# A change to a kernel

A Trainium2 kernel in Tile for eight cores. Each change is traced through the code before it is run; then its result is given, and at the end why.

## The inputs

From the reference program:

~~~python
kernel_name = 'mk_adj_resnorm_d2_adj_128_ddecc1'
def setup_float32(seed: int = 0):
    np.random.seed(seed)
    _w = jnp.asarray
    def _rec_inputs():
        import jax
        import jax.numpy as jnp
        _gk = jax.random.key(0)
        x = -0.0005207 + 1.001 * jax.random.normal(jax.random.fold_in(_gk, 1), (3327, 128), jnp.float32)
        _a = jax.random.bernoulli(jax.random.fold_in(_gk, 2), 0.00120228, (3327, 3327))
        _a = jnp.logical_or(_a, jnp.eye(3327, dtype=bool))
        _af = _a.astype(jnp.float32)
        _af = _af * jax.random.uniform(jax.random.fold_in(_gk, 3), (3327, 3327), jnp.float32, 0.05, 1)
        adj = _af
        return x, adj
    x, adj = _rec_inputs()
    def _L0_gnn_setup():
        import jax, jax.numpy as jnp
        import numpy as np
        N = 16384
        IN_DIM = 128
        OUT_DIM = 128
        def _message(X, A, W):
            deg = jnp.sum(A, axis=1, keepdims=True)
            A_norm = A / jnp.where(deg > 0, deg, 1.0)
            return A_norm @ X @ W
        key = jax.random.key(0)
        k1, k2, k3, k4 = jax.random.split(key, 4)
        X = jax.random.normal(k1, (N, IN_DIM), dtype=jnp.float32)
        A = jax.random.uniform(k2, (N, N), dtype=jnp.float32)
        W_in = jax.random.normal(k3, (IN_DIM, OUT_DIM), dtype=jnp.float32) / np.sqrt(IN_DIM)
        W_out = jax.random.normal(k4, (IN_DIM, OUT_DIM), dtype=jnp.float32) / np.sqrt(IN_DIM)
        return {'X': X, 'A': A, 'W_in': W_in, 'W_out': W_out}
    _L0_gnn_all = _L0_gnn_setup()
    _L0_gnn_in = {k: v for k, v in _L0_gnn_all.items() if k in ('W_in', 'W_out', )}
    del _L0_gnn_all
    def _L1_gnn_setup():
        import jax, jax.numpy as jnp
        import numpy as np
        N = 1024
        D = 128
        H = 8
        key = jax.random.key(0)
        ks = jax.random.split(key, 7)
        s = (D * H) ** (-0.5)
        return {'x': jax.random.normal(ks[0], (N, D), dtype=jnp.float32), 'spatial_encoding': jax.random.normal(ks[1], (N, N), dtype=jnp.float32), 'edge_encoding': jax.random.normal(ks[2], (N, N), dtype=jnp.float32), 'Wq': jax.random.normal(ks[3], (D * H, D), dtype=jnp.float32) * s, 'Wk': jax.random.normal(ks[4], (D * H, D), dtype=jnp.float32) * s, 'Wv': jax.random.normal(ks[5], (D * H, D), dtype=jnp.float32) * s, 'Wo': jax.random.normal(ks[6], (D, D * H), dtype=jnp.float32) * s}
    _L1_gnn_all = _L1_gnn_setup()
    _L1_gnn_in = {k: v for k, v in _L1_gnn_all.items() if k in ('Wq', 'Wk', 'Wv', 'Wo', )}
    del _L1_gnn_all
    return {
        "x": x,
        "adj": adj,
        "L0_gnn_W_in": _L0_gnn_in["W_in"],
        "L0_gnn_W_out": _L0_gnn_in["W_out"],
        "L1_gnn_Wq": _L1_gnn_in["Wq"],
        "L1_gnn_Wk": _L1_gnn_in["Wk"],
        "L1_gnn_Wv": _L1_gnn_in["Wv"],
        "L1_gnn_Wo": _L1_gnn_in["Wo"],
    }
def setup_inputs():
    return {k: jnp.asarray(v).astype(jnp.bfloat16) for k, v in setup_float32(0).items()}
~~~

## The kernel

This version passes the check below.

~~~python
from contextlib import ExitStack
import concourse.bass as bass
from concourse import mybir
from concourse.masks import make_identity
BF = mybir.dt.bfloat16
F32 = mybir.dt.float32
ACT = mybir.ActivationFunctionType
ALU = mybir.AluOpType
N = 3327
D = 128
NT = 26
RW = 416
EPS = 1e-5
SCALE = float(D) ** -0.5
GROUPS = [list(range(8))]
CHUNKS = [(0, 4), (4, 4), (8, 4), (12, 4), (16, 4), (20, 4), (24, 2)]
HR = [(0, 105), (105, 104), (209, 104), (313, 104)]
FR = [(0, 104), (104, 104), (208, 104), (312, 105)]
HEAD_ELEMS = N * 8
BASE = 1024
FLAT = 428032
def input_shard_spec():
    return {}
def kernel(tc, ins, outs):
    nc = tc.nc
    x, adj = ins["x"], ins["adj"]
    out = outs[0]
    pid = nc.partition_id()
    e0 = (pid + 7) // 8
    e7 = (pid + 1) // 8
    row0 = pid * RW
    row_extra = nc.s_assert_within(row0 - e0, 0, 2911, skip_runtime_bounds_check_because="pid is in range(8)")
    row_last = nc.s_assert_within(row0 + 415 - e7, 0, N - 1, skip_runtime_bounds_check_because="pid is in range(8)")
    col0 = nc.s_assert_within(row0 - e0 - e7, 0, N - 417, skip_runtime_bounds_check_because="pid is in range(8)")
    woff = nc.s_assert_within(e0 + e7, 0, 2, skip_runtime_bounds_check_because="pid is in range(8)")
    nxt = nc.s_assert_within(pid + 1 - e7, 0, 7, skip_runtime_bounds_check_because="pid is in range(8)")
    with ExitStack() as st:
        cst = st.enter_context(tc.tile_pool(name="cst", bufs=1))
        dram = st.enter_context(tc.tile_pool(name="dram", bufs=1, space=bass.MemoryType.DRAM))
        qd = dram.tile([FLAT], BF, name="qd")
        kd = dram.tile([FLAT], BF, name="kd")
        vd = dram.tile([FLAT], BF, name="vd")
        od = dram.tile([FLAT], BF, name="od")
        bg = [dram.tile([8, 128, NT * 16 * n], BF, name=f"bg{k}") for k, (_, n) in enumerate(CHUNKS)]
        bnd_in = dram.tile([1024], F32, name="bnd_in")
        bnd_out = dram.tile([8 * 1024], F32, name="bnd_out")
        identb = cst.tile([128, 128], BF, name="identb")
        identf = cst.tile([128, 128], F32, name="identf")
        x1f = cst.tile([105, 4, D], F32, name="x1f")
        woT = cst.tile([128, 8, D], BF, name="woT")
        wT = cst.tile([128, 3, 1024], BF, name="wT")
        xT = cst.tile([128, 417], BF, name="xT")
        mhalf = cst.tile([128, 4], F32, name="mhalf")
        mine = [cst.tile([128, NT, 16 * n], BF, name=f"mine{k}") for k, (_, n) in enumerate(CHUNKS)]
        vaug = [cst.tile([128, NT, 4, 32], BF, name=f"vaug{i}") for i in range(2)]
        kpad = cst.tile([128, NT, 4, 32], BF, name="kpad")
        qpad = cst.tile([128, NT, 4, 32], BF, name="qpad")
        kt = [cst.tile([128, NT * 128], BF, name=f"kt{i}") for i in range(2)]
        qt = [cst.tile([128, NT * 128], BF, name=f"qt{i}") for i in range(2)]
        head = ExitStack()
        hp = head.enter_context(tc.tile_pool(name="hp", bufs=1))
        hps = head.enter_context(tc.tile_pool(name="hps", bufs=1, space=bass.MemoryType.PSUM))
        xs = hp.tile([128, NT, D + 1], BF, name="xs")
        ar = [hp.tile([105, NT * 128], BF, name=f"ar{a}") for a in range(4)]
        aw = hp.tile([128, NT, 418], BF, name="aw")
        xr = hp.tile([105, 4, D], BF, name="xr")
        w0 = hp.tile([128, 2, D], BF, name="w0")
        wnat = hp.tile([128, 3, 8, D], BF, name="wnat")
        wonat = hp.tile([128, 1024], BF, name="wonat")
        warm = hp.tile([128, 512], BF, name="warm")
        onesb = hp.tile([128, 128], BF, name="onesb")
        onec = hp.tile([128, 1], BF, name="onec")
        cmax = hp.tile([105, 4], F32, name="cmax")
        cb = hp.tile([128, 417], BF, name="cb")
        xst = kpad[:].rearrange("p t r h -> p t (r h)")
        nc.sync.dma_start(out=xst[0:127, :, :], in_=x[0:3302, :].rearrange("(p t) c -> p t c", t=NT))
        nc.sync.dma_start(out=xst[127:128, 0:25, :], in_=x[3302:3327, :].rearrange("(p t) c -> p t c", t=25))
        for i, nm in enumerate(("L1_gnn_Wq", "L1_gnn_Wk")):
            nc.sync.dma_start(out=wnat[:, i, :, :], in_=ins[nm][:, :].rearrange("(p b) c -> p b c", b=8))
        nc.scalar.dma_start(out=w0[:, 0, :], in_=ins["L0_gnn_W_in"][:, :])
        nc.scalar.dma_start(out=w0[:, 1, :], in_=ins["L0_gnn_W_out"][:, :])
        nc.vector.memset(warm[:], 0.0)
        for a in range(4):
            nc.vector.memset(ar[a][:, N:N + 1], -30000.0)
        nc.vector.memset(aw[:, :, 417:418], 0.0)
        nc.vector.memset(aw[:, NT - 1, :], 0.0)
        nc.vector.memset(xs[:, 0:NT - 1, D:D + 1], 1.0)
        nc.vector.memset(xs[:, NT - 1, :], 0.0)
        nc.vector.memset(onesb[:], 1.0)
        nc.vector.memset(onec[:], 1.0)
        nc.vector.memset(mhalf[:], -0.5)
        make_identity(nc, identb[:])
        nc.gpsimd.affine_select(out=xs[:, NT - 1, D:D + 1], in_=onec[:], compare_op=ALU.is_ge, fill=0.0, base=126,
                                pattern=[[0, 1]], channel_multiplier=-1)
        nc.sync.dma_start(out=ar[0][0:1, 0:N], in_=adj[bass.ds(row_extra, 1), :])
        nc.sync.dma_start(out=ar[0][1:105, 0:N], in_=adj[bass.ds(row0, 104), :])
        nc.sync.dma_start(out=ar[1][0:104, 0:N], in_=adj[bass.ds(row0 + 104, 104), :])
        nc.sync.dma_start(out=ar[2][0:104, 0:N], in_=adj[bass.ds(row0 + 208, 104), :])
        nc.sync.dma_start(out=ar[3][0:103, 0:N], in_=adj[bass.ds(row0 + 312, 103), :])
        nc.sync.dma_start(out=ar[3][103:104, 0:N], in_=adj[bass.ds(row_last, 1), :])
        nc.sync.dma_start(out=aw[127:128, 0:25, 0:417], in_=adj[3302:3327, bass.ds(col0, 417)].rearrange("(p t) c -> p t c", p=1))
        for t0, t1 in ((0, 7), (7, 14), (14, 20), (20, 26)):
            nc.sync.dma_start(out=aw[0:127, t0:t1, 0:417],
                              in_=adj[0:3302, bass.ds(col0, 417)].rearrange("(p t) c -> p t c", t=NT)[:, t0:t1, :])
        nc.sync.dma_start(out=xr[0:1, 0, :], in_=x[bass.ds(row_extra, 1), :])
        nc.sync.dma_start(out=xr[1:105, 0, :], in_=x[bass.ds(row0, 104), :])
        nc.sync.dma_start(out=xr[0:104, 1, :], in_=x[bass.ds(row0 + 104, 104), :])
        nc.sync.dma_start(out=xr[0:104, 2, :], in_=x[bass.ds(row0 + 208, 104), :])
        nc.sync.dma_start(out=xr[0:103, 3, :], in_=x[bass.ds(row0 + 312, 103), :])
        nc.sync.dma_start(out=xr[103:104, 3, :], in_=x[bass.ds(row_last, 1), :])
        nc.sync.dma_start(out=wnat[:, 2, :, :], in_=ins["L1_gnn_Wv"][:, :].rearrange("(p b) c -> p b c", b=8))
        nc.sync.dma_start(out=wonat[:], in_=ins["L1_gnn_Wo"][:, :])
        nc.gpsimd.memset(vaug[0][:], 0.0)
        nc.gpsimd.memset(vaug[0][:, :, :, 8:9], 1.0)
        nc.gpsimd.memset(qpad[:], 0.0)
        py0 = hps.tile([108, D + 1], F32, name="py")
        pyb = hps.tile([108, 3, D + 1], F32, name="pyb")
        wps = hps.tile([128, 512], F32, name="mm")
        pw0 = hps.tile([108, D + 1], F32, name="pw0")
        pwb = hps.tile([108, 3, D + 1], F32, name="pwb")
        for i in range(20):
            nc.tensor.matmul(wps[:], lhsT=warm[:, 0:128], rhs=warm[:], start=True, stop=True)
        at = hp.tile([128, NT, 417], BF, name="at")
        yi = hp.tile([128, 417], BF, name="yi")
        yo_w = hp.tile([128, 418], BF, name="yo_w")
        yo = hp.tile([128, 417], BF, name="yo")
        z = hp.tile([105, 4, D], F32, name="z")
        mv = hp.tile([105, 4, 2], F32, name="mv")
        ve = hp.tile([105, 4], F32, name="ve")
        rstd = hp.tile([105, 4], F32, name="rstd")
        x1b = hp.tile([105, 4, D], BF, name="x1b")
        x1h = hp.tile([105, 4, D], F32, name="x1h")
        nc.gpsimd.memset(mv[:], 1.0)
        nc.vector.tensor_copy(out=xs[:, 0:NT - 1, 0:D], in_=xst[:, 0:NT - 1, :])
        nc.vector.tensor_copy(out=xs[0:127, NT - 1, 0:D], in_=xst[0:127, NT - 1, :])
        def wt_transpose(i):
            pt = hps.tile([128, 1024], BF, name="tr", bufs=3)
            for b in range(8):
                nc.tensor.transpose(pt[:, b * 128:(b + 1) * 128], wnat[:, i, b, :], identb[:])
            nc.scalar.copy(out=wT[:, i, :].rearrange("c (j h) -> c h j", h=8), in_=pt[:].rearrange("c (h j) -> c h j", h=8))
        nc.gpsimd.memset(kpad[:], 0.0)
        def inv_deg(ps, n):
            m = hp.tile([108, 3, 2], F32, name="dm", bufs=4)
            nc.vector.tensor_scalar(out=m[:, 0:n, 0:1], in0=ps[:, 0:n, D:D + 1], scalar1=0.0, scalar2=None, op0=ALU.is_le)
            nc.vector.scalar_tensor_tensor(out=m[:, 0:n, 1:2], in0=ps[:, 0:n, D:D + 1], scalar=0.0, in1=m[:, 0:n, 0:1], op0=ALU.max, op1=ALU.add)
            nc.vector.reciprocal(m[:, 0:n, 1:2], m[:, 0:n, 1:2])
            return m
        def scaled(ps, i, m, eng):
            yn = hp.tile([108, D], BF, name="yn", bufs=8)
            if eng is nc.scalar:
                nc.scalar.mul(yn[:], ps[:, i, 0:D], m[:, i, 1:2])
            else:
                nc.vector.tensor_scalar(out=yn[:], in0=ps[:, i, 0:D], scalar1=m[:, i, 1:2], scalar2=None, op0=ALU.mult)
            return yn
        def at_block(a, dve=()):
            l0, R = HR[a]
            for gi, (t0, tn) in enumerate(((0, 9), (9, 9), (18, 8))):
                pt = hps.tile([128, 9, 106], BF, name="tr", bufs=3)
                for t in range(tn):
                    nc.tensor.transpose(pt[:, t, 0:R], ar[a][0:R, bass.ds(t0 + t, 128, step=NT)], identb[0:R, 0:R])
                if gi in dve:
                    nc.vector.tensor_copy(out=at[:, t0:t0 + tn, l0:l0 + R], in_=pt[:, 0:tn, 0:R])
                else:
                    nc.scalar.copy(out=at[:, t0:t0 + tn, l0:l0 + R], in_=pt[:, 0:tn, 0:R])
        def in_block(a, ts=range(NT)):
            l0, R = HR[a]
            dst = py0[0:R, :] if a == 0 else pyb[0:R, a - 1, :]
            for t in ts:
                nc.tensor.matmul(dst, lhsT=at[:, t, l0:l0 + R], rhs=xs[:, t, :], start=(t == 0), stop=(t == NT - 1))
        def in_flip(a, yn):
            l0, R = HR[a]
            pt = hps.tile([128, 9, 106], BF, name="tr", bufs=3)
            nc.tensor.transpose(pt[:, 0, 0:R], yn[0:R, :], identb[0:R, 0:R])
            nc.vector.tensor_copy(out=yi[:, l0:l0 + R], in_=pt[:, 0, 0:R])
        def c_bcast(a):
            l0, R = HR[a]
            dg = hp.tile([105, 105], BF, name="dg", bufs=2)
            nc.scalar.mul(dg[0:R, 0:R], identb[0:R, 0:R], cmax[0:R, a:a + 1])
            pt = hps.tile([128, 512], F32, name="mm")
            nc.tensor.matmul(pt[:, 0:R], lhsT=onesb[0:R, :], rhs=dg[0:R, 0:R], start=True, stop=True)
            nc.scalar.copy(out=cb[:, l0:l0 + R], in_=pt[:, 0:R])
        def row_max(a):
            R = HR[a][1]
            m5 = mine[5][:].rearrange("p a b -> p (a b)")
            m4 = mine[4][:].rearrange("p a b -> p (a b)")
            fold = [m5[0:R, 0:1664], m4[0:R, 0:832], m4[0:R, 832:1248], m4[0:R, 1248:1456]]
            src = ar[a][0:R, :]
            w = 3328
            for dst in fold:
                w //= 2
                nc.vector.tensor_tensor(out=dst, in0=src[:, 0:w], in1=src[:, w:2 * w], op=ALU.max)
                src = dst
            nc.vector.tensor_reduce(out=cmax[0:R, a:a + 1], in_=src, op=ALU.max, axis=mybir.AxisListType.X)
        def shift_block(a, eng):
            l0, R = HR[a]
            eng.tensor_tensor(out=at[:, :, l0:l0 + R], in0=at[:, :, l0:l0 + R],
                              in1=cb[:, l0:l0 + R].unsqueeze(1).broadcast_to((128, NT, R)), op=ALU.subtract)
        FW = [(0, 108), (108, 104), (212, 103), (315, 103)]
        def out_block(i, ts):
            l0, R = FW[i]
            for t in ts:
                nc.tensor.matmul(pw0[0:R, :] if i == 0 else pwb[0:R, i - 1, :], lhsT=aw[:, t, l0:l0 + R], rhs=xs[:, t, :], start=(t == 0), stop=(t == NT - 1))
        def out_flip(i, yn):
            l0, R = FW[i]
            pt = hps.tile([128, 9, 110], BF, name="tr", bufs=3)
            nc.tensor.transpose(pt[:, 0, 0:R], yn[0:R, :], identb[0:R, 0:R])
            nc.vector.tensor_copy(out=yo_w[:, l0:l0 + R], in_=pt[:, 0, 0:R])
        def ln_stats(f):
            l0, R = HR[f]
            pz = hps.tile([128, 512], F32, name="tr", bufs=3)
            nc.tensor.matmul(pz[0:R, 0:D], lhsT=yi[:, l0:l0 + R], rhs=w0[:, 0, :], start=True, stop=False)
            nc.tensor.matmul(pz[0:R, 0:D], lhsT=yo[:, l0:l0 + R], rhs=w0[:, 1, :], start=False, stop=True)
            nc.vector.tensor_tensor(out=z[0:R, f, :], in0=pz[0:R, 0:D], in1=xr[0:R, f, :], op=ALU.add)
            bs = hp.tile([105, 6], F32, name="bs", bufs=2)
            nc.vector.bn_stats(out=bs[0:R, :], in_=z[0:R, f, :])
            nc.vector.bn_aggr(out=mv[0:R, f, :], in_=bs[0:R, :])
        def ln_rstd(f0, f1):
            nc.vector.tensor_scalar(out=ve[:, f0:f1], in0=mv[:, f0:f1, 1], scalar1=EPS, scalar2=None, op0=ALU.add)
            nc.gpsimd.tensor_tensor(out=rstd[:, f0:f1], in0=ve[:, f0:f1], in1=mhalf[0:105, f0:f1], op=ALU.pow)
        def ln_apply(f):
            l0, R = HR[f]
            nc.vector.tensor_scalar(out=x1b[0:R, f, :], in0=z[0:R, f, :], scalar1=mv[0:R, f, 0:1], scalar2=rstd[0:R, f:f + 1],
                                    op0=ALU.subtract, op1=ALU.mult)
            pt = hps.tile([128, 1024], BF, name="tr", bufs=3)
            nc.tensor.transpose(pt[:, 0:R], x1b[0:R, f, :], identb[0:R, 0:R])
            nc.vector.tensor_copy(out=xT[:, l0:l0 + R], in_=pt[:, 0:R])
        def make_mine(k):
            c0, n = CHUNKS[k]
            nc.scalar.activation(out=mine[k][:].rearrange("p a (t b) -> p a t b", b=16),
                                 in_=at[:, :, 1:417].rearrange("p a (b t) -> p a t b", t=NT)[:, :, c0:c0 + n, :], func=ACT.Exp, scale=2.0)
        def qkv_dma(f, i, sb):
            l0, R = HR[f]
            dst = (qd, kd, vd)[i]
            nc.sync.dma_start(out=dst[bass.ds(pid * 128 + l0 * 1024, R * 1024)].rearrange("(p f) -> p f", f=1024), in_=sb[0:R, :])
        def dview(t, hg, parts, p0, elems):
            return bass.AP(t[:].tensor, t[:].offset + BASE + HEAD_ELEMS * 4 * hg + 208 * p0, [[208, parts], [HEAD_ELEMS, 4], [1, elems]])
        def qkv_first(i, eng=None):
            l0, R = HR[0]
            sb = hp.tile([105, 1024], BF, name="qkvsb", bufs=3)
            for h in range(2):
                pz = hps.tile([128, 512], F32, name=("mm", "py")[h])
                nc.tensor.matmul(pz[0:R, :], lhsT=xT[:, l0:l0 + R], rhs=wT[:, i, h * 512:(h + 1) * 512], start=True, stop=True)
                if eng is None:
                    nc.vector.tensor_copy(out=sb[0:R, h * 512:(h + 1) * 512], in_=pz[0:R, :])
                else:
                    nc.scalar.copy(out=sb[0:R, h * 512:(h + 1) * 512], in_=pz[0:R, :])
            qkv_dma(0, i, sb)
        mk3 = cst.tile([1, 2], BF, name="mk3")
        kvc = [cst.tile([128, 4, 208], BF, name=f"kvc{i}") for i in range(3)]
        def fill_v(hg):
            nc.gpsimd.tensor_copy(out=vaug[hg % 2][:, :, :, 0:8].rearrange("p t r h -> p r t h"),
                                  in_=kvc[2][:].rearrange("p r (t h) -> p r t h", h=8))
        def load_kqv(hg):
            for i, src in enumerate((kd, qd, vd)):
                nc.sync.dma_start(out=kvc[i][:], in_=dview(src, hg, 128, 0, 208))
            eng = nc.vector if hg == 0 else nc.gpsimd
            for t0, t1 in ((0, 4), (4, NT)) if hg == 0 else ((0, NT),):
                for dst, src in ((kpad, kvc[0]), (qpad, kvc[1])):
                    eng.tensor_copy(out=dst[:, t0:t1, :, 0:8].rearrange("p t r h -> p r t h"),
                                    in_=src[:].rearrange("p r (t h) -> p r t h", h=8)[:, :, t0:t1, :])
            m = nc.gpsimd.tensor_copy(out=mk3[0:1, 0:1], in_=kvc[1][0:1, 0, 0:1]) if hg == 0 else None
            if hg > 0:
                fill_v(hg)
            return m
        def transpose_kq(hg, is_q, t0, pool=None):
            src = qpad if is_q else kpad
            n = min(4, NT - t0)
            pt = hps.tile([128, 1024], BF, name="tr", bufs=3) if pool else ps.tile([128, 1024], BF, name="acc")
            for t in range(n):
                nc.tensor.transpose(pt[:, t * 128:(t + 1) * 128], src[:, t0 + t, :, :].rearrange("p r h -> p (r h)"), identb[:])
            if is_q:
                nc.vector.tensor_copy(
                    out=qt[hg % 2][:, t0 * 128:(t0 + n) * 128].rearrange("p (r t b) -> p t r b", r=8, t=n),
                    in_=pt[:, 0:n * 128].rearrange("p (t r b) -> p t r b", t=n, r=8))
            else:
                nc.vector.tensor_copy(out=kt[hg % 2][:, t0 * 128:(t0 + n) * 128], in_=pt[:, 0:n * 128])
        order = tc.manual_schedule(engines={mybir.EngineType.PE, mybir.EngineType.DVE, mybir.EngineType.Activation, mybir.EngineType.Pool})
        order.__enter__()
        p0 = py0[:].unsqueeze(1)
        q0 = pw0[:].unsqueeze(1)
        nc.vector.memset(py0[96:108, :], 0.0)
        nc.vector.memset(pyb[96:108, :, :], 0.0)
        nc.vector.memset(pw0[96:108, :], 0.0)
        nc.vector.memset(pwb[96:108, :, :], 0.0)
        wt_transpose(0)
        row_max(0)
        at_block(0, (2,))
        row_max(1)
        at_block(1, (2,))
        c_bcast(0)
        in_block(0)
        shift_block(0, nc.gpsimd)
        row_max(2)
        at_block(2, (2,))
        c_bcast(1)
        in_block(1)
        shift_block(1, nc.gpsimd)
        row_max(3)
        at_block(3, (2,))
        c_bcast(2)
        in_block(2)
        yin0 = scaled(p0, 0, inv_deg(p0, 1), nc.scalar)
        wt_transpose(1)
        out_block(0, range(0, 26))
        shift_block(2, nc.vector)
        c_bcast(3)
        yn0 = scaled(q0, 0, inv_deg(q0, 1), nc.vector)
        in_flip(0, yin0)
        in_block(3, range(0, 13))
        out_flip(0, yn0)
        nc.vector.tensor_copy(out=yo[:, 1:105], in_=yo_w[:, bass.ds(woff, 104)])
        nc.vector.tensor_copy(out=yo[:, 0:1], in_=yo_w[:, bass.ds(e7, 1)])
        in_block(3, range(13, 26))
        ln_stats(0)
        ln_rstd(0, 1)
        shift_block(3, nc.vector)
        wt_transpose(2)
        out_block(1, range(0, 26))
        ln_apply(0)
        for k in range(5):
            make_mine(k)
        qkv_first(1)
        qkv_first(0)
        out_block(2, range(0, 26))
        out_block(3, range(0, 26))
        qkv_first(2, nc.scalar)
        for k in range(5, 7):
            make_mine(k)
        min_ = inv_deg(pyb, 3)
        yins = [scaled(pyb, i, min_, nc.vector) for i in range(3)]
        for i in range(1, 4):
            in_flip(i, yins[i - 1])
        mout = inv_deg(pwb, 3)
        yns = [scaled(pwb, i, mout, nc.vector) for i in range(3)]
        for i in range(1, 4):
            out_flip(i, yns[i - 1])
        nc.vector.tensor_copy(out=yo[:, 105:417], in_=yo_w[:, bass.ds(woff + 104, 312)])
        for f in range(1, 4):
            ln_stats(f)
        ln_rstd(1, 4)
        pt = hps.tile([128, 1024], BF, name="tr", bufs=3)
        for b in range(8):
            nc.tensor.transpose(pt[:, b * 128:(b + 1) * 128], wonat[:, b * 128:(b + 1) * 128], identb[:])
        nc.scalar.copy(out=woT[:], in_=pt[:].rearrange("p (b c) -> p b c", b=8))
        last = load_kqv(0)
        transpose_kq(0, False, 0, hps)
        transpose_kq(0, True, 0, hps)
        for f in range(1, 4):
            ln_apply(f)
        for f, (l0, R) in enumerate(HR):
            nc.gpsimd.tensor_scalar(out=x1h[0:R, f, :], in0=z[0:R, f, :], scalar1=mv[0:R, f, 0:1], scalar2=rstd[0:R, f:f + 1],
                                    op0=ALU.subtract, op1=ALU.mult)
        order.__exit__(None, None, None)
        nc.gpsimd.memset(vaug[1][:], 0.0)
        nc.gpsimd.memset(vaug[1][:, :, :, 8:9], 1.0)
        nc.gpsimd.dma_start(out=od[0:512].unsqueeze(0), in_=warm[0:1, :])
        nc.gpsimd.dma_start(out=od[512:1024].unsqueeze(0), in_=warm[0:1, :])
        nc.gpsimd.dma_start(out=od[FLAT - 1152:FLAT - 640].unsqueeze(0), in_=warm[0:1, :])
        nc.gpsimd.dma_start(out=od[FLAT - 640:FLAT - 128].unsqueeze(0), in_=warm[0:1, :])
        make_identity(nc, identf[:])
        for f, (l0, R) in enumerate(FR):
            done = 0
            while done < R:
                li = l0 + done
                hf = [i for i, (a0, ra) in enumerate(HR) if a0 <= li < a0 + ra][0]
                hp0 = li - HR[hf][0]
                n = min(R - done, HR[hf][1] - hp0)
                nc.sync.dma_start(out=x1f[done:done + n, f, :], in_=x1h[hp0:hp0 + n, hf, :])
                done += n
        head.close()
        main = ExitStack()
        mp = main.enter_context(tc.tile_pool(name="mp", bufs=1, reuse_waits="tile"))
        ps = main.enter_context(tc.tile_pool(name="ps", bufs=2, space=bass.MemoryType.PSUM, reuse_waits="tile"))
        qsb = {}
        def qkv_task(f, i, h):
            l0, R = HR[f]
            if h == 0:
                qsb[(f, i)] = mp.tile([105, 1024], BF, name="qkvsb", bufs=2)
            sb = qsb[(f, i)]
            pz = ps.tile([128, 512], F32, name="acc")
            nc.tensor.matmul(pz[0:R, :], lhsT=xT[:, l0:l0 + R], rhs=wT[:, i, h * 512:(h + 1) * 512], start=True, stop=True)
            nc.vector.tensor_copy(out=sb[0:R, h * 512:(h + 1) * 512], in_=pz[0:R, :])
            if h == 1:
                qkv_dma(f, i, sb)
        tasks = []
        urgent = []
        slots = []
        for hg in range(4):
            for k in range(7):
                if k < 6:
                    for t in range(NT):
                        for r in range(4):
                            slots.append((hg, k, t, r))
                else:
                    for t in range(0, NT, 2):
                        for r in range(4):
                            slots.append((hg, k, t, r))
        bch = {}
        accs = {}
        ops = {}
        def get_b(hg, k):
            if (hg, k) not in bch:
                w = 16 * CHUNKS[k][1]
                b = mp.tile([128, 8, NT * w], BF, name="bch", bufs=2, padded_shape=None) if False else mp.tile([128, 8, NT * 64], BF, name="bch", bufs=2)
                for r in range(0, 8, 2):
                    nc.sync.dma_start(out=b[:, r:r + 2, 0:NT * w], in_=bg[k][r:r + 2, :, :].rearrange("r p f -> p r f"))
                bch[(hg, k)] = b[:, :, 0:NT * w].rearrange("p r (t c) -> p r t c", c=w)
            return bch[(hg, k)]
        def final_rows(f):
            l0, R = FR[f]
            env = {}
            def f1():
                orow = mp.tile([105, 1024], BF, name="orow")
                nc.sync.dma_start(out=orow[0:R, :], in_=od[bass.ds(pid * 128 + l0 * 1024, R * 1024)].rearrange("(p f) -> p f", f=1024))
                env["orow"] = orow
            def f2():
                orow = env["orow"]
                pt = ps.tile([128, 8, 128], BF, name="acc")
                for b in range(8):
                    nc.tensor.transpose(pt[:, b, 0:R], orow[0:R, b * 128:(b + 1) * 128], identb[0:R, 0:R])
                oT = mp.tile([128, 8, 105], BF, name="oT")
                nc.vector.tensor_copy(out=oT[:, :, 0:R], in_=pt[:, :, 0:R])
                env["oT"] = oT
            def f3():
                oT = env["oT"]
                pp = ps.tile([128, 512], F32, name="acc")
                for b in range(8):
                    nc.tensor.matmul(pp[0:R, 0:D], lhsT=oT[:, b, 0:R], rhs=woT[:, b, :], start=(b == 0), stop=(b == 7))
                z2 = mp.tile([105, D], F32, name="z2")
                nc.vector.tensor_tensor(out=z2[0:R, :], in0=pp[0:R, 0:D], in1=x1f[0:R, f, :], op=ALU.add)
                if f == 0:
                    b0 = mp.tile([1, 1024], F32, name="b0")
                    nc.vector.memset(b0[:], 0.0)
                    nc.vector.tensor_copy(out=b0[0:1, 0:D], in_=pp[0:1, 0:D])
                    nc.sync.dma_start(out=bnd_in[:].unsqueeze(0), in_=b0[:])
                    with tc.collective(replica_groups=GROUPS, shared_outs=[bnd_out[:]], sems=1) as cc:
                        inc = cc.remote_dma_broadcast_einops(bnd_out[:], bnd_in[:], remote_sem=cc.sems[0], repeat="R c -> S (R c)")
                        cc.wait_inc(cc.sems[0], inc, acquire=[bnd_out[:]])
                if f == 3:
                    nc.vector.tensor_tensor(out=z2[0:R, :], in0=z2[0:R, :], in1=nb[0:R, :], op=ALU.add)
                env["z2"] = z2
            def f4():
                z2 = env["z2"]
                bs = mp.tile([105, 6], F32, name="bs2")
                mv2 = mp.tile([105, 2], F32, name="mv2")
                ve2 = mp.tile([105, 1], F32, name="ve2")
                rs2 = mp.tile([105, 1], F32, name="rs2")
                nc.vector.bn_stats(out=bs[0:R, :], in_=z2[0:R, :])
                nc.vector.bn_aggr(out=mv2[0:R, :], in_=bs[0:R, :])
                nc.vector.tensor_scalar(out=ve2[0:R, :], in0=mv2[0:R, 1:2], scalar1=EPS, scalar2=None, op0=ALU.add)
                nc.gpsimd.tensor_tensor(out=rs2[0:R, :], in0=ve2[0:R, :], in1=mhalf[0:R, 0:1], op=ALU.pow)
                y = mp.tile([128, D], BF, name="y", bufs=2)
                nc.gpsimd.memset(y[:], 0.0)
                nc.vector.tensor_scalar(out=y[0:R, :], in0=z2[0:R, :], scalar1=mv2[0:R, 0:1], scalar2=rs2[0:R, :], op0=ALU.subtract, op1=ALU.mult)
                ev = mp.tile([128, 8, D], BF, name="ev", bufs=2)
                with tc.collective(replica_groups=GROUPS, shared_outs=[ev[:]], sems=1) as cc:
                    inc = cc.remote_dma_broadcast_einops(ev[:], y[:], remote_sem=cc.sems[0], repeat="R p f -> S p R f")
                    cc.wait_inc(cc.sems[0], inc, acquire=[ev[:]])
                for s in range(8):
                    lo = 1 if f == 0 else 0
                    hi = R - 1 if (f == 3 and s == 7) else R
                    g0 = RW * s - 1 + l0 + lo
                    eng = nc.scalar if (f == 3 and s % 2 == 1) else nc.sync
                    eng.dma_start(out=out[g0:g0 + hi - lo, :], in_=ev[lo:hi, s, :])
            return [f1, f2, f3, f4]
        nb = mp.tile([105, D], F32, name="nb")
        nc.gpsimd.memset(nb[:], 0.0)
        def load_nb():
            nc.sync.dma_start(out=nb[104:105, :], in_=bnd_out[bass.ds(nxt * 1024, D)].unsqueeze(0))
        def finish_chunk(hg, k):
            c0, n = CHUNKS[k]
            w = 128 * n
            acc = accs.pop((hg, k))
            if hg not in ops:
                ops[hg] = mp.tile([128, 4, NT, 8], BF, name="op", bufs=2)
            op = ops[hg]
            oa = mp.tile([128, 512], F32, name="oa")
            nc.vector.tensor_copy(out=oa[:, 0:w].rearrange("p (t r b) -> p r t b", t=n, r=8),
                                  in_=acc[:, 0:w].rearrange("p (r t b) -> p r t b", r=8, t=n))
            def t1():
                pt = ps.tile([128, 4, 4, 32], F32, name="acc")
                for tt in range(n):
                    nc.tensor.transpose(pt[:, tt, :, :].rearrange("p r h -> p (r h)"), oa[:, tt * 128:(tt + 1) * 128], identf[:])
                rc = mp.tile([128, 4, 4, 1], F32, name="rc")
                nc.vector.reciprocal(rc[:, 0:n], pt[:, 0:n, :, 8:9])
                nc.vector.tensor_tensor(out=op[:, :, c0:c0 + n, :].rearrange("p r t h -> p t r h"), in0=pt[:, 0:n, :, 0:8],
                                        in1=rc[:, 0:n].broadcast_to((128, n, 4, 8)), op=ALU.mult)
                if k == 6:
                    nc.sync.dma_start(out=dview(od, hg, 127, 0, 208), in_=op[0:127].rearrange("p r t h -> p r (t h)"))
                    nc.sync.dma_start(out=dview(od, hg, 1, 127, 200), in_=op[127:128, :, 0:25, :].rearrange("p r t h -> p r (t h)"))
            urgent.append(t1)
            if k == 6:
                urgent.extend(final_rows(hg))
                if hg == 1:
                    urgent.append(load_nb)
        bch0 = mp.tile([128, 8, NT * 64], BF, name="bch", bufs=2)
        bch[(0, 0)] = bch0[:].rearrange("p r (t c) -> p r t c", c=64)
        with tc.issue_after(last.ins):
            with tc.collective(replica_groups=GROUPS, shared_outs=[bch0[:]], sems=1) as cc:
                inc = cc.remote_dma_broadcast_einops(
                    bch0[:], mine[0][:].rearrange("p t c -> p (t c)"), remote_sem=cc.sems[0], repeat="R p f -> S p R f")
                cc.wait_inc(cc.sems[0], inc, acquire=[bch0[:]])
        fill_v(0)
        def store_piece0():
            for r in range(0, 8, 2):
                nc.sync.dma_start(out=bg[0][r:r + 2, :, :].rearrange("r p f -> p r f"), in_=bch0[:, r:r + 2, :])
        mk = mp.tile([1, 8], F32, name="mk")
        def marked(i, fn):
            nc.vector.memset(mk[0:1, i:i + 1], 0.0)
            m = nc.gpsimd.tensor_copy(out=mk2[0:1, i:i + 1], in_=mk[0:1, i:i + 1])
            with tc.issue_after(m.ins):
                fn()
        mk2 = mp.tile([1, 8], F32, name="mk2")
        def send_piece(k):
            with tc.collective(replica_groups=GROUPS, shared_outs=[bg[k][:]], sems=1) as cc:
                inc = cc.remote_dma_broadcast_einops(
                    bg[k][:], mine[k][:].rearrange("p t c -> p (t c)"), remote_sem=cc.sems[0], repeat="R p f -> S R p f")
                cc.wait_inc(cc.sems[0], inc, acquire=[bg[k][:]])
        for t0 in range(4, NT, 4):
            tasks.append(lambda t0=t0: transpose_kq(0, False, t0))
        for t0 in range(4, NT, 4):
            tasks.append(lambda t0=t0: transpose_kq(0, True, t0))
        for f in (1, 2, 3):
            for i in (1, 0, 2):
                for h in range(2):
                    tasks.append(lambda f=f, i=i, h=h: qkv_task(f, i, h))
        def queue_hg(hg):
            tasks.append(lambda: load_kqv(hg))
            for is_q in (False, True):
                for t0 in range(0, NT, 4):
                    tasks.append(lambda is_q=is_q, t0=t0: transpose_kq(hg, is_q, t0))
        queue_hg(1)
        ns = len(slots)
        nu = (ns + 2) // 3
        nq = ns // 4
        first_unit = {}
        for i, (hg, k, t, r) in enumerate(slots):
            first_unit.setdefault((hg, k), i // 3)
        ets = {}
        state = {"m": 0, "p": 0}
        def et_of(s):
            return ets[s // 12], s % 12
        def qk_unit(u):
            us = slots[3 * u:3 * u + 3]
            if (3 * u) % 12 == 0:
                ets[3 * u // 12] = mp.tile([128, 12, 512], BF, name="et", bufs=3)
            et, o = et_of(3 * u)
            sc = ps.tile([128, 3, 512], F32, name="sc")
            for i, (hg, k, t, r) in enumerate(us):
                c0, n = CHUNKS[k]
                w = 128 * n
                for j in range(512 // w):
                    nc.tensor.matmul(sc[:, i, j * w:(j + 1) * w],
                                     lhsT=kt[hg % 2][32 * r:32 * r + 8, (t + j) * 128:(t + j + 1) * 128],
                                     rhs=qt[hg % 2][32 * r:32 * r + 8, c0 * 128:c0 * 128 + w], start=True, stop=True)
            nc.scalar.activation(out=et[:, o:o + len(us), :], in_=sc[:, 0:len(us), :], func=ACT.Exp, scale=SCALE)
        def mult_quad(q):
            hg, k, t, _ = slots[4 * q]
            et, o = et_of(4 * q)
            c0, n = CHUNKS[k]
            w = 128 * n
            b = get_b(hg, k)
            for j in range(512 // w):
                e = et[:, o:o + 4, j * w:(j + 1) * w].rearrange("p h (r c) -> p h r c", r=8)
                bb = b[:, :, t + j, :].unsqueeze(1).broadcast_to((128, 4, 8, 16 * n))
                nc.vector.tensor_tensor(out=e, in0=e, in1=bb, op=ALU.mult)
        def pv_quad(q):
            hg, k, t, _ = slots[4 * q]
            et, o = et_of(4 * q)
            c0, n = CHUNKS[k]
            w = 128 * n
            if t == 0:
                accs[(hg, k)] = ps.tile([128, 512], F32, name="acc")
            for j in range(512 // w):
                for r in range(4):
                    nc.tensor.matmul(accs[(hg, k)][32 * r:32 * r + 32, 0:w], lhsT=vaug[hg % 2][:, t + j, r, :],
                                     rhs=et[:, o + r, j * w:(j + 1) * w], start=(t + j == 0), stop=(t + j == NT - 1),
                                     skip_group_check=True)
            if t + 512 // w == NT:
                finish_chunk(hg, k)
                if k == 0 and hg in (1, 2):
                    queue_hg(hg + 1)
                return True
            return False
        nexttask = 0
        sends = (11, 44, 78, 112, 146, 180)
        with tc.manual_schedule(engines={mybir.EngineType.PE, mybir.EngineType.DVE, mybir.EngineType.Activation}):
            for u in range(nu + 8):
                if u < nu:
                    qk_unit(u)
                if u == 24:
                    store_piece0()
                if u in sends:
                    k = sends.index(u) + 1
                    marked(k, lambda: send_piece(k))
                nxt_u = u + 20
                if nxt_u < nu:
                    hgk = slots[3 * nxt_u][0:2]
                    if first_unit[hgk] <= nxt_u - 0 and u > 20:
                        get_b(*hgk)
                while u >= 8 and state["m"] < nq and (4 * state["m"] + 3) // 3 <= u:
                    mult_quad(state["m"])
                    state["m"] += 1
                lag = 8 if u < 20 else (5 if u < nu - 8 else 2)
                while state["p"] < nq and (4 * state["p"] + 3) // 3 <= u - lag:
                    if pv_quad(state["p"]):
                        nexttask = max(nexttask, u + 3)
                    state["p"] += 1
                if u >= nexttask and (urgent or tasks) and u < nu:
                    (urgent or tasks).pop(0)()
                    nexttask = u + (1 if u < 3 else 3)
        while urgent or tasks:
            (urgent or tasks).pop(0)()
        main.close()
~~~

## The check

Each version is built for the chip and then run in the instruction-level simulator with its race detector on. The run must end, and the outputs must be finite and agree with the reference within bounds. A version can fail by a data race, a semaphore race, a deadlock, NaN or inf, wrong values, a read of memory that it has not written, or a refusal by the build. The simulator fills memory that was never written with NaN and refuses most reads of bytes that still belong to an earlier tile. Tile gives a tile its slot at its first write; tiles of one tag take their slots in the order in which the code first writes them, while other ready work may be reordered; a deadlock over slots is found when the kernel is built.

## Change 1, to the kernel above

~~~diff
--- before.py
+++ after.py
@@ -19,6 +19,7 @@
 HEAD_ELEMS = N * 8
 BASE = 1024
 FLAT = 428032
+SAFE = (30.0 / (1.02 * D * SCALE)) ** 2
 def input_shard_spec():
     return {}
 def kernel(tc, ins, outs):
@@ -40,7 +41,7 @@
         qd = dram.tile([FLAT], BF, name="qd")
         kd = dram.tile([FLAT], BF, name="kd")
         vd = dram.tile([FLAT], BF, name="vd")
-        od = dram.tile([FLAT], BF, name="od")
+        od = dram.tile([2 * FLAT], BF, name="od")
         bg = [dram.tile([8, 128, NT * 16 * n], BF, name=f"bg{k}") for k, (_, n) in enumerate(CHUNKS)]
         bnd_in = dram.tile([1024], F32, name="bnd_in")
         bnd_out = dram.tile([8 * 1024], F32, name="bnd_out")
@@ -48,10 +49,14 @@
         identf = cst.tile([128, 128], F32, name="identf")
         x1f = cst.tile([105, 4, D], F32, name="x1f")
         woT = cst.tile([128, 8, D], BF, name="woT")
-        wT = cst.tile([128, 3, 1024], BF, name="wT")
+        wTb = cst.tile([128, NT * 128], BF, name="wTb")
+        wT = wTb[:, 0:3072].rearrange("p (a b) -> p a b", a=3)
         xT = cst.tile([128, 417], BF, name="xT")
         mhalf = cst.tile([128, 4], F32, name="mhalf")
-        mine = [cst.tile([128, NT, 16 * n], BF, name=f"mine{k}") for k, (_, n) in enumerate(CHUNKS)]
+        mineb = cst.tile([128, NT * 416], BF, name="mineb")
+        mine = [mineb[:, NT * 16 * c0:NT * 16 * (c0 + n)].rearrange("p (t c) -> p t c", t=NT) for c0, n in CHUNKS]
+        wsq = cst.tile([128, 2], F32, name="wsq")
+        unsafe = cst.tile([1, 1], mybir.dt.int32, name="unsafe")
         vaug = [cst.tile([128, NT, 4, 32], BF, name=f"vaug{i}") for i in range(2)]
         kpad = cst.tile([128, NT, 4, 32], BF, name="kpad")
         qpad = cst.tile([128, NT, 4, 32], BF, name="qpad")
@@ -181,8 +186,8 @@
             nc.scalar.copy(out=cb[:, l0:l0 + R], in_=pt[:, 0:R])
         def row_max(a):
             R = HR[a][1]
-            m5 = mine[5][:].rearrange("p a b -> p (a b)")
-            m4 = mine[4][:].rearrange("p a b -> p (a b)")
+            m5 = mine[5].rearrange("p a b -> p (a b)")
+            m4 = mine[4].rearrange("p a b -> p (a b)")
             fold = [m5[0:R, 0:1664], m4[0:R, 0:832], m4[0:R, 832:1248], m4[0:R, 1248:1456]]
             src = ar[a][0:R, :]
             w = 3328
@@ -226,7 +231,7 @@
             nc.vector.tensor_copy(out=xT[:, l0:l0 + R], in_=pt[:, 0:R])
         def make_mine(k):
             c0, n = CHUNKS[k]
-            nc.scalar.activation(out=mine[k][:].rearrange("p a (t b) -> p a t b", b=16),
+            nc.scalar.activation(out=mine[k].rearrange("p a (t b) -> p a t b", b=16),
                                  in_=at[:, :, 1:417].rearrange("p a (b t) -> p a t b", t=NT)[:, :, c0:c0 + n, :], func=ACT.Exp, scale=2.0)
         def qkv_dma(f, i, sb):
             l0, R = HR[f]
@@ -282,6 +287,9 @@
         nc.vector.memset(pyb[96:108, :, :], 0.0)
         nc.vector.memset(pw0[96:108, :], 0.0)
         nc.vector.memset(pwb[96:108, :, :], 0.0)
+        sq = hp.tile([128, 1024], F32, name="sq")
+        for i in range(2):
+            nc.scalar.activation(out=sq[:], in_=wnat[:, i, :, :].rearrange("p a b -> p (a b)"), func=ACT.Square, accum_out=wsq[:, i:i + 1])
         wt_transpose(0)
         row_max(0)
         at_block(0, (2,))
@@ -371,6 +379,77 @@
         main = ExitStack()
         mp = main.enter_context(tc.tile_pool(name="mp", bufs=1, reuse_waits="tile"))
         ps = main.enter_context(tc.tile_pool(name="ps", bufs=2, space=bass.MemoryType.PSUM, reuse_waits="tile"))
+        flag = {}
+        def weigh():
+            pt = ps.tile([128, 512], F32, name="acc")
+            for i in range(2):
+                nc.tensor.transpose(pt[0:1, i * 128:(i + 1) * 128], wsq[:, i:i + 1], identf[:])
+            wm = mp.tile([1, 3], F32, name="wm")
+            nc.vector.tensor_reduce(out=wm[0:1, 0:2], in_=pt[0:1, 0:256].rearrange("p (a b) -> p a b", a=2), op=ALU.max, axis=mybir.AxisListType.X)
+            nc.vector.tensor_tensor(out=wm[0:1, 2:3], in0=wm[0:1, 0:1], in1=wm[0:1, 1:2], op=ALU.mult)
+            nc.vector.tensor_scalar(out=wm[0:1, 0:1], in0=wm[0:1, 2:3], scalar1=SAFE, scalar2=None, op0=ALU.is_le)
+            nc.vector.tensor_scalar(out=unsafe[:], in0=wm[0:1, 0:1], scalar1=-1.0, scalar2=1.0, op0=ALU.mult, op1=ALU.add)
+        def exact_softmax():
+            sf = mineb[:, 0:2 * NT * 128].bitcast(F32)
+            ab = mineb[:, 2 * NT * 128:3 * NT * 128]
+            kT = wTb
+            kst = mp.tile([128, 208], BF, name="x_k")
+            vst = mp.tile([128, 208], BF, name="x_v")
+            qst = mp.tile([128, 8], BF, name="x_q")
+            qT = mp.tile([8, 128], BF, name="x_qT")
+            eT = mp.tile([128, 128], BF, name="x_eT", bufs=2)
+            sm = mp.tile([128, 4], F32, name="x_sm")
+            ob = mp.tile([128, 8], BF, name="x_o")
+            zr = mp.tile([1, 1024], BF, name="x_z")
+            nc.vector.memset(zr[:], 0.0)
+            nc.sync.dma_start(out=od[FLAT:FLAT + 1024].unsqueeze(0), in_=zr[:])
+            nc.sync.dma_start(out=od[2 * FLAT - 1152:2 * FLAT - 128].unsqueeze(0), in_=zr[:])
+            with tc.For_i(0, 16, 1) as h:
+                base = h * HEAD_ELEMS + BASE
+                nc.sync.dma_start(out=kst[:], in_=kd[bass.ds(base, 128 * 208)].rearrange("(p f) -> p f", f=208))
+                nc.sync.dma_start(out=vst[:], in_=vd[bass.ds(base, 128 * 208)].rearrange("(p f) -> p f", f=208))
+                for t0 in range(0, NT, 8):
+                    n = min(8, NT - t0)
+                    pt = ps.tile([128, 1024], BF, name="acc")
+                    for t in range(n):
+                        nc.tensor.transpose(pt[0:8, t * 128:(t + 1) * 128], kst[:, (t0 + t) * 8:(t0 + t + 1) * 8], identb[:])
+                    nc.vector.tensor_copy(out=kT[0:8, t0 * 128:(t0 + n) * 128], in_=pt[0:8, 0:n * 128])
+                with tc.For_i(0, NT, 1) as nt:
+                    n0 = nc.s_assert_within(nt * 128 - nt // 25, 0, N - 128, skip_runtime_bounds_check_because="nt is in range(26)")
+                    nc.sync.dma_start(out=qst[:], in_=qd[bass.ds(base + n0 * 8, 1024)].rearrange("(p f) -> p f", f=8))
+                    nc.vector.memset(ab[:, N:N + 1], -30000.0)
+                    nc.sync.dma_start(out=ab[:, 0:N], in_=adj[bass.ds(n0, 128), :])
+                    pt = ps.tile([128, 1024], BF, name="acc")
+                    nc.tensor.transpose(pt[0:8, 0:128], qst[:], identb[:])
+                    nc.vector.tensor_copy(out=qT[:], in_=pt[0:8, 0:128])
+                    av = ab.rearrange("n (p t) -> n t p", t=NT)
+                    for c0 in range(0, 7, 3):
+                        sc = ps.tile([128, 3, 512], F32, name="sc")
+                        for c in range(c0, min(c0 + 3, 7)):
+                            w = 512 if c < 6 else 256
+                            nc.tensor.matmul(sc[:, c - c0, 0:w], lhsT=qT[:], rhs=kT[0:8, c * 512:c * 512 + w], start=True, stop=True)
+                            nc.vector.scalar_tensor_tensor(
+                                out=sf[:, c * 512:c * 512 + w].rearrange("n (t p) -> n t p", p=128),
+                                in0=sc[:, c - c0, 0:w].rearrange("n (t p) -> n t p", p=128), scalar=0.5 * SCALE,
+                                in1=av[:, 4 * c:4 * c + w // 128, :], op0=ALU.mult, op1=ALU.add)
+                    nc.vector.tensor_reduce(out=sm[:, 0:1], in_=sf, op=ALU.max, axis=mybir.AxisListType.X)
+                    nc.vector.tensor_scalar(out=sm[:, 1:2], in0=sm[:, 0:1], scalar1=-2.0, scalar2=None, op0=ALU.mult)
+                    nc.scalar.activation(out=ab, in_=sf, func=ACT.Exp, scale=2.0, bias=sm[:, 1:2], accum_out=sm[:, 2:3])
+                    po = ps.tile([128, 512], F32, name="acc")
+                    for t in range(NT):
+                        pt = ps.tile([128, 3072], BF, name="sc")
+                        nc.tensor.transpose(pt[:, 0:128], ab[:, t * 128:(t + 1) * 128], identb[:])
+                        eT = mp.tile([128, 128], BF, name="x_eT", bufs=2)
+                        nc.vector.tensor_copy(out=eT[:], in_=pt[:, 0:128])
+                        nc.tensor.matmul(po[:, 0:8], lhsT=eT[:], rhs=vst[:, t * 8:(t + 1) * 8], start=(t == 0), stop=(t == NT - 1))
+                    nc.vector.reciprocal(sm[:, 3:4], sm[:, 2:3])
+                    nc.vector.tensor_scalar(out=ob[:], in0=po[:, 0:8], scalar1=sm[:, 3:4], scalar2=None, op0=ALU.mult)
+                    nc.sync.dma_start(out=od[bass.ds(FLAT + base + n0 * 8, 1024)].rearrange("(p f) -> p f", f=8), in_=ob[:])
+        def guard():
+            flag["v"] = nc.values_load(unsafe[0:1, 0:1], min_val=0, max_val=1,
+                                       skip_runtime_bounds_check_because="unsafe is one minus a comparison result")
+            with tc.If(flag["v"] > 0):
+                exact_softmax()
         qsb = {}
         def qkv_task(f, i, h):
             l0, R = HR[f]
@@ -411,7 +490,7 @@
             env = {}
             def f1():
                 orow = mp.tile([105, 1024], BF, name="orow")
-                nc.sync.dma_start(out=orow[0:R, :], in_=od[bass.ds(pid * 128 + l0 * 1024, R * 1024)].rearrange("(p f) -> p f", f=1024))
+                nc.sync.dma_start(out=orow[0:R, :], in_=od[bass.ds(pid * 128 + flag["v"] * FLAT + l0 * 1024, R * 1024)].rearrange("(p f) -> p f", f=1024))
                 env["orow"] = orow
             def f2():
                 orow = env["orow"]
@@ -498,7 +577,7 @@
         with tc.issue_after(last.ins):
             with tc.collective(replica_groups=GROUPS, shared_outs=[bch0[:]], sems=1) as cc:
                 inc = cc.remote_dma_broadcast_einops(
-                    bch0[:], mine[0][:].rearrange("p t c -> p (t c)"), remote_sem=cc.sems[0], repeat="R p f -> S p R f")
+                    bch0[:], mine[0].rearrange("p t c -> p (t c)"), remote_sem=cc.sems[0], repeat="R p f -> S p R f")
                 cc.wait_inc(cc.sems[0], inc, acquire=[bch0[:]])
         fill_v(0)
         def store_piece0():
@@ -514,12 +593,13 @@
         def send_piece(k):
             with tc.collective(replica_groups=GROUPS, shared_outs=[bg[k][:]], sems=1) as cc:
                 inc = cc.remote_dma_broadcast_einops(
-                    bg[k][:], mine[k][:].rearrange("p t c -> p (t c)"), remote_sem=cc.sems[0], repeat="R p f -> S R p f")
+                    bg[k][:], mine[k].rearrange("p t c -> p (t c)"), remote_sem=cc.sems[0], repeat="R p f -> S R p f")
                 cc.wait_inc(cc.sems[0], inc, acquire=[bg[k][:]])
         for t0 in range(4, NT, 4):
             tasks.append(lambda t0=t0: transpose_kq(0, False, t0))
         for t0 in range(4, NT, 4):
             tasks.append(lambda t0=t0: transpose_kq(0, True, t0))
+        tasks.append(weigh)
         for f in (1, 2, 3):
             for i in (1, 0, 2):
                 for h in range(2):
@@ -588,6 +668,8 @@
             for u in range(nu + 8):
                 if u < nu:
                     qk_unit(u)
+                if u == 205:
+                    guard()
                 if u == 24:
                     store_piece0()
                 if u in sends:
~~~

### Trace

1. Hunks in order.
 - Constant `SAFE`.
 - `od` grows to `2 * FLAT` elements.
 - `wT` becomes a view of `wTb` (3328 columns), and the seven `mine` tiles become views of `mineb`. `wsq` and `unsafe` are new.
 - `row_max` and `make_mine` drop `[:]`.
 - Two `Square` activations with `accum_out=wsq`, using the new hp tile `sq`.
 - New `weigh`, `exact_softmax` and `guard`, with tags `acc`, `sc`, `wm`, `x_*`.
 - `f1` reads `od` at `flag["v"] * FLAT`.
 - The sends use the views.
 - `weigh` is queued as a task, and `guard()` runs at `u == 205`.

2. Views. `mineb` has 26·416 = 10816 columns. Piece k spans 416·c0 to 416·(c0+n): piece 0 is 0–1664, piece 4 is 6656–8320, piece 5 is 8320–9984, piece 6 is 9984–10816. The folds use 1664 columns of piece 5 and 1456 of piece 4, as before. `make_mine` later overwrites both with 1664 columns each, and the reads of the folds precede it on the same tracked bytes. `wT` is the first 3072 columns of `wTb`, indexed as before. Closed.

3. Space, cst with 32-byte padding: 256+512+2048+2048+6656+864+32+21632+32+32+13312+6656+6656+13312+13312+32+4992 = 92384. For mp: qkvsb 4096, bch 53248, orow 2048, oT 1696, z2 512, b0 4096, the four LN smalls 128, y 512, ev 4096, nb 512, op 3328, oa 2048, rc 64, et 36864, mk and mk2 64, wm 32, x_k and x_v 832, x_q 32, x_qT 256, x_eT 512, x_sm and x_o 64, x_z 2048: 117088. The total is 209472. The Trainium skill's SBUF page gives about 208 KiB usable, so about 3,400 bytes remain. The head phase has `sq` at 4096 and comes to about 201 KB. Both fit.

4. PSUM: hps is unchanged at 8 banks. In ps, `acc` is 2 banks and `sc` 2×3. The new `sc` form `[128, 3072]` BF is 6144 bytes, three banks, the same size. Closed.

5. `Square`: input `wnat[:, i]`, 1024 bf16, written by the first sync DMAs; out `sq` F32; accumulator `wsq[:, i]`. Both columns of `wsq` are written before `weigh`, which is emitted in the second scheduled block. Legal on ScalarE.

6. `weigh`: `wsq[:, i:i+1]` is [128,1] F32 and `identf` is [128,128], giving a [1,128] output at `pt[0:1, ...]`, 256 columns in one bank. The second transpose cannot lose the first's data, because clearing flags does not touch bytes. The reduce maps [1,2,128] to [1,2]; the rest are one-partition VectorE operations. `unsafe` becomes 1 − comparison as int32.

7. What value does the flag take? Each partition sums 1024 squares of values scaled by 1/32, so about 1; the maximum product is perhaps 1.5. `SAFE` is (30/(1.02·11.31))² ≈ 6.76. The comparison is 1 and `unsafe` is 0 on every core. The branch is built but not entered, and `f1` reads the first half of `od`, as the old code did.

8. Is `flag["v"]` set before `f1` uses it? Head group 0 has 676 slots, about 225.3 units. With lag 5 its last quad comes near u = 230, and only then does `urgent.extend(final_rows(hg))` run. `guard()` is at 205. Is `weigh` emitted before 205? It is the 13th task; with one task per three units and a few `t1` delays, it lands around u = 30–50. Closed.

9. Do the buffers that the branch overwrites still have readers to come? `wTb`: the eighteen `qkv_task`s are task numbers 14 to 31, done near u = 100. `mineb`: the last send is u = 180, printed before the guard, and reads only `mine[6]`, which the branch does not write; the sends before it are earlier accesses that Tile orders. `kd`, `qd` and `vd` are fully written by `qkv_first` and the same tasks. Closed.

10. Slots inside the branch. At u = 205, pv has reached about unit 200, slot 600; chunk (0,5) covers slots 520–623, so its accumulator holds one `acc` slot across the `If`. Does the branch then need two at once? The four `pt` tiles for `kT` are each written, copied and finished. In the inner loop `pt` ends at the `qT` copy, before `po` is first written. One `acc` slot suffices. `sc` from `qk_unit(205)` ends at its activation; inside, each `sc` tile is drained by VectorE before the one two later. `x_eT` is allocated once without a write, then in the loop with two slots; the unwritten one takes none. No cycle appears.

11. Bounds in the branch. h = 0: base 1024. h = 15: base 400264, and `kd` read to 426888 of 428032. Written data reaches at least 427008 (pid 0) and starts at most at 896 (pid 7). nt = 0: n0 = 0; nt = 12: 1536; nt = 25: 3200 − 1 = 3199 = N − 128. The output ends at 428032 + 400264 + 25592 + 1024 = 854912 of 856064. `f1` ends at most at 896 + 428032 + 427008 = 855936. Closed.

12. Shapes in the branch. `sf` is 6656 bf16 columns viewed as 3328 F32; `ab` is columns 6656–9984. The chunks write 6·512 + 256 = 3328. Column N of `ab` holds −30000, matching key p = 127, t = 25. The matmuls of `qT` with `kT` contract over 8 partitions from base 0, and 512 F32 is one bank. `scalar_tensor_tensor` has one PSUM input only. Legal.

13. Is control flow inside the manual block a hang? The `If` is a discrete unit for the scheduler, so engines place it between units 205 and 206. The condition is the same on all cores and nothing collective lies inside. The printed lines show no wait inside the branch that a skipped branch would owe to later code beyond what Tile itself emits. Builder treatment of nested loops under `manual_schedule` is not visible here.

14. Is `od` read unordered? `f1`'s dynamic range covers both halves, so it overlaps the `t1` stores and the zero DMAs; Tile orders them. The zero rows at both ends of the first half remain at unchanged indices.

15. Weighing: no fault is certain. The riskiest new access is the branch's overwrite of `mineb` and `wTb`, closed by the order of sends (last at 180) and tasks before `if u == 205:`, and by a flag of 0. What is left is the builder's handling of the nested branch and a margin of about 3,400 bytes. The version is expected to pass.

Verdict before the run: it passes the check (chance of passing: 70 in 100).

### Result

The version deadlocked.

~~~text
concourse.bass_interp.DeadlockException: Deadlock detected!
Tile y_8642 (needed by I-8643, InstMemset from kernel.py::532) is waiting for a slot of tag 'y' (without tag= or offset=, a tile's tag is its name) of pool 'mp' (bufs=2); all of that tag's slots are held by y_3861, y_6251.
Tile bch_3317 (needed by I-3318, InstDMACopy from kernel.py::485) is waiting for a slot of tag 'bch' (without tag= or offset=, a tile's tag is its name) of pool 'mp' (bufs=2); all of that tag's slots are held by bch_2583, bch_2914.
Tile acc_3105 (needed by I-3079, BassTileConditionalBlock from kernel.py::451) is waiting for a slot of tag 'acc' (without tag= or offset=, a tile's tag is its name) of pool 'ps' (bufs=2); only 1 of that tag's slots is held (by acc_2817), but this control-flow block can't start until as many are free as its body uses.
If the tiles on a line above must be live at the same time, raise bufs= for their tag or give some of them another tag.
Core 0, ins I-3311, InstTensorTensor from kernel.py::646 deadlocked waiting for instruction I-3079, BassTileConditionalBlock from kernel.py::451 to start in instruction I-3311
Core 0, ins I-3313, InstMatmult from kernel.py::633 deadlocked waiting for instruction I-3079, BassTileConditionalBlock from kernel.py::451 to start in instruction I-3313
Core 0, ins I-3313, InstMatmult from kernel.py::633 deadlocked waiting for instruction I-3304, InstMatmult from kernel.py::441 to start in instruction I-3313
Core 0, ins I-3314, InstMatmult from kernel.py::633 deadlocked waiting for instruction I-3313, InstMatmult from kernel.py::633 to start in instruction I-3314
Core 0, ins I-3314, InstMatmult from kernel.py::633 deadlocked waiting for instruction I-3304, InstMatmult from kernel.py::441 to start in instruction I-3314
Core 0, ins I-3315, InstMatmult from kernel.py::633 deadlocked waiting for instruction I-3313, InstMatmult from kernel.py::633 to start in instruction I-3315
[cut]
~~~

## Trying a fix

The message's third line is the root: the conditional block I-3079 (line 451, `with tc.If(flag["v"] > 0):`) wants more free `acc` slots than remain beside acc_2817, so its body counts for both. Chunk (0,5) covers slots 520-623 and its accumulator, likely acc_2817, lives until quad 155. With lag 5 that quad is issued at u = 212, while `guard()` is issued at u = 205. PE and VectorE keep program order, so I-3311 and I-3313 wait for the block and the block waits for what follows them. The `bch` and `y` lines are likely consequences; the message is cut. Step 10 counted one live tile, but the body's `acc` tiles take both slots. The added `pt` and `po` tiles with `name="acc"` set it off. The repair here leaves `acc` out of the body. PSUM is full at eight banks, and both `sc` slots drain before the block, so all three places use `sc`; moving the guard would need a gap between accumulators.

~~~diff
--- before.py
+++ after.py
@@ -411,5 +411,5 @@
                 for t0 in range(0, NT, 8):
                     n = min(8, NT - t0)
-                    pt = ps.tile([128, 1024], BF, name="acc")
+                    pt = ps.tile([128, 1024], BF, name="sc")
                     for t in range(n):
                         nc.tensor.transpose(pt[0:8, t * 128:(t + 1) * 128], kst[:, (t0 + t) * 8:(t0 + t + 1) * 8], identb[:])
@@ -420,5 +420,5 @@
                     nc.vector.memset(ab[:, N:N + 1], -30000.0)
                     nc.sync.dma_start(out=ab[:, 0:N], in_=adj[bass.ds(n0, 128), :])
-                    pt = ps.tile([128, 1024], BF, name="acc")
+                    pt = ps.tile([128, 1024], BF, name="sc")
                     nc.tensor.transpose(pt[0:8, 0:128], qst[:], identb[:])
                     nc.vector.tensor_copy(out=qT[:], in_=pt[0:8, 0:128])
@@ -436,5 +436,5 @@
                     nc.vector.tensor_scalar(out=sm[:, 1:2], in0=sm[:, 0:1], scalar1=-2.0, scalar2=None, op0=ALU.mult)
                     nc.scalar.activation(out=ab, in_=sf, func=ACT.Exp, scale=2.0, bias=sm[:, 1:2], accum_out=sm[:, 2:3])
-                    po = ps.tile([128, 512], F32, name="acc")
+                    po = ps.tile([128, 512], F32, name="sc")
                     for t in range(NT):
                         pt = ps.tile([128, 3072], BF, name="sc")
~~~

The body then needs only `sc`, whose two slots come free through the activations of units 204 and 205, issued before the block. Inside, `po` holds one slot while each transpose tile uses the other and is copied before the next, so two suffice. PSUM stays at eight banks and SBUF is unchanged. The risk is another wait or a build refusal around the nested loops that this deadlock hid; that is moderate. Chance of passing: 77 in 100.

The patched version passed the check.

The pass confirms that the block can start without `acc` in its body; the body's exact count stays inferred. With a flag of 0, the run tests no arithmetic inside the branch, and the patched version was not run on a chip. The patch cures the fault; in the branch, `po` leaves one `sc` slot for the transpose tiles. "The message's third line" is the third Tile line, the fourth printed. "The body then needs only `sc`" holds for PSUM: the `x_` tiles also need slots.

## Why change 1 failed

The rule that decides the case is in the message: a control-flow block "can't start until as many are free as its body uses". A body is therefore weighed per tag as a whole at its entry, and here the slot that acc_2817 holds across the block counts against it. Before the change there was no block, and each short-lived `acc` tile could use the slot beside the live accumulator.

On a chip. The build stops while the instructions are being ordered, so no program exists and nothing reaches a chip.

The trace in hindsight. Step 10 went wrong. It rightly found one `acc` slot held across the `If`, then concluded "One `acc` slot suffices" by following lifetimes in straight-line order: "`pt` ends at the `qT` copy, before `po` is first written". It did not ask what the block as a whole must find free at entry. The printed body had three `acc` allocation sites inside nested `For_i` loops, against one free slot whose neighbour could be released only by work printed after `guard()`; that was the place to stop.

Step 13 cited the discrete unit, but asked only about the condition, collectives and waits owed after a skipped branch, not slots needed to enter it. Step 7's flag of 0 gave no protection, since slots are assigned at build time whichever way the branch goes. Step 15's "no fault is certain" fell with step 10. A slip without effect is in step 9: the last send is issued before the guard, at u = 180, but `if u in sends:` is printed after `guard()`.

To carry over. When a control-flow block such as an `If` has its own pool tiles and a fixed place in the order, compare, per tag, the slots its body uses with those free at entry, and check that any slot it still lacks is released by work that does not have to follow the block. A slot held across the block does no harm if enough others are free.
